# Filler matmuls on the tensor engine to keep its clock up through phase changes (sampling hand-over, start and end of sampling, before the down projection)

A Trainium2 kernel in raw Bass, reviewed for correctness before it was run.

## The reference

~~~python
import numpy as np
import jax
import jax.numpy as jnp
def _softmax(x, axis=-1):
    return jax.nn.softmax(x, axis=axis)
def _gelu(x):
    return jax.nn.gelu(x, approximate=True)
def _silu(x):
    return jax.nn.silu(x)
def _sigmoid(x):
    return jax.nn.sigmoid(x)
def _layernorm(x, axis=-1, eps=1e-05):
    m = jnp.mean(x, axis=axis, keepdims=True)
    v = jnp.var(x, axis=axis, keepdims=True)
    return (x - m) / jnp.sqrt(v + eps)
def _scatter_add(tgt, idx, src, axis=0):
    return tgt.at[idx].add(src)
def _segment_sum(src, seg, n):
    return jax.ops.segment_sum(src, seg, n)
kernel_name = 'mk_xattn_ffn_d2_seqx_r4_f63f3b'
def setup_inputs(seed: int=0):
    np.random.seed(seed)
    _w = jnp.asarray
    def _rec_inputs():
        import jax
        import jax.numpy as jnp
        _rk = jax.random.key(seed)
        x = -0.000125 + 0.9999 * jax.random.normal(jax.random.fold_in(_rk, 1), (32, 128, 256), jnp.float32)
        _lenS = 128 - jax.random.randint(jax.random.fold_in(_rk, 7), (32,), 0, max(1, 128 // 4) + 1, jnp.int32)
        _lenS2 = 128 - jax.random.randint(jax.random.fold_in(_rk, 8), (32,), 0, max(1, 128 // 4) + 1, jnp.int32)
        _ctx_1024P = jax.random.normal(jax.random.fold_in(_rk, 11), (32, 16, 256), jnp.float32)
        _ctx_1024c = jax.random.dirichlet(jax.random.fold_in(_rk, 511), 0.3 * jnp.ones((16,), jnp.float32), (32, 128))
        _ctx_1024t = jnp.einsum('bsk,bkd->bsd', _ctx_1024c, _ctx_1024P)
        _ctx_1024t = _ctx_1024t * jax.lax.rsqrt(jnp.mean(jnp.square(_ctx_1024t)) + 1e-12) * 0.953939
        ctx_1024 = -1.52775e-05 + 0.999936 * (_ctx_1024t + 0.3 * jax.random.normal(jax.random.fold_in(_rk, 611), (32, 128, 256), jnp.float32))
        return (x, ctx_1024)
    x, ctx_1024 = _rec_inputs()
    def _L0_xattn_setup():
        import jax, jax.numpy as jnp
        import numpy as np
        import math
        B, L, D, H = (8, 1024, 256, 16)
        DK = D // H
        FACTOR = 1
        def _linear(x, W, b):
            return jnp.einsum('bld,od->blo', x, W) + b
        rng = jax.random.key(seed)
        ks = jax.random.split(rng, 11)
        s = 0.02
        return {'query': jax.random.normal(ks[0], (B, L, D), jnp.float32), 'key': jax.random.normal(ks[1], (B, L, D), jnp.float32), 'value': jax.random.normal(ks[2], (B, L, D), jnp.float32), 'Wq': jax.random.normal(ks[3], (D, D), jnp.float32) * s, 'bq': jax.random.normal(ks[4], (D,), jnp.float32) * s, 'Wk': jax.random.normal(ks[5], (D, D), jnp.float32) * s, 'bk': jax.random.normal(ks[6], (D,), jnp.float32) * s, 'Wv': jax.random.normal(ks[7], (D, D), jnp.float32) * s, 'bv': jax.random.normal(ks[8], (D,), jnp.float32) * s, 'Wo': jax.random.normal(ks[9], (D, D), jnp.float32) * s, 'bo': jax.random.normal(ks[10], (D,), jnp.float32) * s}
    _L0_xattn_all = _L0_xattn_setup()
    _L0_xattn_in = {k: v for k, v in _L0_xattn_all.items() if k in ('Wq', 'bq', 'Wk', 'bk', 'Wv', 'bv', 'Wo', 'bo')}
    del _L0_xattn_all
    def _L0_ffn_setup():
        import jax, jax.numpy as jnp
        import numpy as np
        B, N, D = (4, 512, 256)
        SPARSITY = 0.01
        key = jax.random.key(seed)
        k1, k2, k3 = jax.random.split(key, 3)
        x = jax.random.normal(k1, (B, N, D), dtype=jnp.float32)
        spatial = jax.random.normal(k2, (D, D), dtype=jnp.float32) * 0.02
        freq = jnp.fft.fft(spatial, axis=-1)
        k = int(D * SPARSITY)
        mag = jnp.abs(freq)
        kth = jax.lax.top_k(mag, k)[0][:, -1:]
        w_sparse = jnp.where(mag >= kth, freq, 0.0 + 0j)
        bias = jax.random.normal(k3, (D,), dtype=jnp.float32) * 0.01
        return {'x': x, 'w_freq_real': jnp.real(w_sparse).astype(jnp.float32), 'w_freq_imag': jnp.imag(w_sparse).astype(jnp.float32), 'bias': bias}
    _L0_ffn_all = _L0_ffn_setup()
    _L0_ffn_in = {k: v for k, v in _L0_ffn_all.items() if k in ('w_freq_real', 'w_freq_imag', 'bias')}
    del _L0_ffn_all
    def _L1_xattn_setup():
        import jax, jax.numpy as jnp
        import numpy as np
        H, P = (16, 4)
        B, L, D = (2, 1024, 256)
        rng = jax.random.key(seed)
        ks = jax.random.split(rng, 12)
        w = lambda k, shape, s=0.02: jax.random.normal(k, shape, jnp.float32) * s
        return {'query': jax.random.normal(ks[0], (B, L, D), jnp.float32), 'key': jax.random.normal(ks[1], (B, L, D), jnp.float32), 'value': jax.random.normal(ks[2], (B, L, D), jnp.float32), 'w_qk': w(ks[3], (D, 2 * D)), 'b_qk': jnp.zeros((2 * D,), jnp.float32), 'w_value': w(ks[4], (D, D)), 'b_value': jnp.zeros((D,), jnp.float32), 'w_off': w(ks[5], (D, H * P * 2)), 'b_off': w(ks[6], (H * P * 2,), 0.3), 'w_attw': w(ks[7], (D, H * P)), 'b_attw': jnp.zeros((H * P,), jnp.float32), 'w_out': w(ks[8], (D, D)), 'b_out': jnp.zeros((D,), jnp.float32)}
    _L1_xattn_all = _L1_xattn_setup()
    _L1_xattn_in = {k: v for k, v in _L1_xattn_all.items() if k in ('w_qk', 'b_qk', 'w_value', 'b_value', 'w_off', 'b_off', 'w_attw', 'b_attw', 'w_out', 'b_out')}
    del _L1_xattn_all
    def _L1_ffn_setup():
        import jax, jax.numpy as jnp
        import numpy as np
        BLOCK = 32
        W_BITS = 4
        ACT_BITS = 16
        def act_qdq(x):
            qmax = 2.0 ** (ACT_BITS - 1) - 1.0
            scale = jnp.maximum(jnp.max(jnp.abs(x)) / qmax, 1e-12)
            return jnp.clip(jnp.round(x / scale), -qmax - 1.0, qmax) * scale
        def fixed_qdq_u16(x):
            scale = 1.0 / 65536.0
            return jnp.clip(jnp.round(x / scale), 0.0, 65535.0) * scale
        def lpbq_dequant(w):
            O, I = w.shape
            qmax = 2.0 ** (W_BITS - 1) - 1.0
            wb = w.reshape(O, I // BLOCK, BLOCK)
            s = jnp.maximum(jnp.max(jnp.abs(wb), axis=-1, keepdims=True) / qmax, 1e-12)
            wq = jnp.clip(jnp.round(wb / s), -qmax - 1.0, qmax) * s
            return wq.reshape(O, I)
        key = jax.random.key(seed)
        k1, k2, k3, k4 = jax.random.split(key, 4)
        B, S, H, I = (2, 1024, 256, 768)
        x = jax.random.normal(k1, (B, S, H), jnp.float32)
        w_gate = jax.random.normal(k2, (I, H), jnp.float32) * 0.02
        w_up = jax.random.normal(k3, (I, H), jnp.float32) * 0.02
        w_down = jax.random.normal(k4, (H, I), jnp.float32) * 0.02
        return {'x': x, 'w_gate': w_gate, 'w_up': w_up, 'w_down': w_down}
    _L1_ffn_all = _L1_ffn_setup()
    _L1_ffn_in = {k: v for k, v in _L1_ffn_all.items() if k in ('w_gate', 'w_up', 'w_down')}
    del _L1_ffn_all
    return {'x': x, 'ctx_1024': ctx_1024, 'L0_xattn_Wq': _L0_xattn_in['Wq'], 'L0_xattn_bq': _L0_xattn_in['bq'], 'L0_xattn_Wk': _L0_xattn_in['Wk'], 'L0_xattn_bk': _L0_xattn_in['bk'], 'L0_xattn_Wv': _L0_xattn_in['Wv'], 'L0_xattn_bv': _L0_xattn_in['bv'], 'L0_xattn_Wo': _L0_xattn_in['Wo'], 'L0_xattn_bo': _L0_xattn_in['bo'], 'L0_ffn_w_freq_real': _L0_ffn_in['w_freq_real'], 'L0_ffn_w_freq_imag': _L0_ffn_in['w_freq_imag'], 'L0_ffn_bias': _L0_ffn_in['bias'], 'L1_xattn_w_qk': _L1_xattn_in['w_qk'], 'L1_xattn_b_qk': _L1_xattn_in['b_qk'], 'L1_xattn_w_value': _L1_xattn_in['w_value'], 'L1_xattn_b_value': _L1_xattn_in['b_value'], 'L1_xattn_w_off': _L1_xattn_in['w_off'], 'L1_xattn_b_off': _L1_xattn_in['b_off'], 'L1_xattn_w_attw': _L1_xattn_in['w_attw'], 'L1_xattn_b_attw': _L1_xattn_in['b_attw'], 'L1_xattn_w_out': _L1_xattn_in['w_out'], 'L1_xattn_b_out': _L1_xattn_in['b_out'], 'L1_ffn_w_gate': _L1_ffn_in['w_gate'], 'L1_ffn_w_up': _L1_ffn_in['w_up'], 'L1_ffn_w_down': _L1_ffn_in['w_down']}
def reference(x, ctx_1024, L0_xattn_Wq, L0_xattn_bq, L0_xattn_Wk, L0_xattn_bk, L0_xattn_Wv, L0_xattn_bv, L0_xattn_Wo, L0_xattn_bo, L0_ffn_w_freq_real, L0_ffn_w_freq_imag, L0_ffn_bias, L1_xattn_w_qk, L1_xattn_b_qk, L1_xattn_w_value, L1_xattn_b_value, L1_xattn_w_off, L1_xattn_b_off, L1_xattn_w_attw, L1_xattn_b_attw, L1_xattn_w_out, L1_xattn_b_out, L1_ffn_w_gate, L1_ffn_w_up, L1_ffn_w_down):
    import jax
    import jax.numpy as jnp
    def _L0_xattn_ref(query, key, value, Wq, bq, Wk, bk, Wv, bv, Wo, bo):
        import jax, jax.numpy as jnp
        import numpy as np
        import math
        B, L, D, H = (8, 1024, 256, 16)
        DK = D // H
        FACTOR = 1
        def _linear(x, W, b):
            return jnp.einsum('bld,od->blo', x, W) + b
        Bx, Lx, _ = query.shape
        Q = _linear(query, Wq, bq).reshape(Bx, Lx, H, DK).transpose(0, 2, 1, 3)
        K = _linear(key, Wk, bk).reshape(Bx, Lx, H, DK).transpose(0, 2, 1, 3)
        V = _linear(value, Wv, bv).reshape(Bx, Lx, H, DK).transpose(0, 2, 1, 3)
        Qf = jnp.fft.rfft(Q, axis=2)
        Kf = jnp.fft.rfft(K, axis=2)
        corr = jnp.fft.irfft(Qf * jnp.conj(Kf), n=Lx, axis=2)
        corr_mean = corr.mean(axis=-1)
        top_k = max(1, int(FACTOR * math.log(Lx + 1)))
        top_k = min(top_k, Lx)
        top_w, top_idx = jax.lax.top_k(corr_mean, top_k)
        top_w = jax.nn.softmax(top_w, axis=-1)
        pos = jnp.arange(Lx)
        out = jnp.zeros_like(V)
        for i in range(top_k):
            gidx = (pos[None, None, :] - top_idx[:, :, i, None]) % Lx
            rolled = jnp.take_along_axis(V, gidx[..., None], axis=2)
            out = out + top_w[:, :, i, None, None] * rolled
        out = out.transpose(0, 2, 1, 3).reshape(Bx, Lx, D)
        out = _linear(out, Wo, bo)
        return out
    def _L0_ffn_ref(x, w_freq_real, w_freq_imag, bias):
        import jax, jax.numpy as jnp
        import numpy as np
        B, N, D = (4, 512, 256)
        SPARSITY = 0.01
        w = jax.lax.complex(w_freq_real, w_freq_imag)
        x_freq = jnp.fft.fft(x, axis=-1)
        y_freq = jnp.einsum('bnd,do->bno', x_freq, w)
        y = jnp.real(jnp.fft.ifft(y_freq, axis=-1))
        return y + bias
    def _L1_xattn_ref(query, key, value, w_qk, b_qk, w_value, b_value, w_off, b_off, w_attw, b_attw, w_out, b_out):
        import jax, jax.numpy as jnp
        import numpy as np
        H, P = (16, 4)
        B, L, D = value.shape
        Dh = D // H
        _qk = query @ w_qk + b_qk
        v = (value @ w_value + b_value).reshape(B, L, H, Dh).transpose(0, 2, 1, 3)
        off = (query @ w_off + b_off).reshape(B, L, H, P, 2)
        attw = jax.nn.softmax((query @ w_attw + b_attw).reshape(B, L, H, P), axis=-1)
        ref_y = jnp.linspace(0.0, 1.0, L)
        sx = jnp.clip(off[..., 0], 0.0, 1.0)
        sy = jnp.clip(ref_y[None, :, None, None] + off[..., 1], 0.0, 1.0)
        ix = ((sx + 1.0) * L - 1.0) * 0.5
        iy = ((sy + 1.0) * 1.0 - 1.0) * 0.5
        x0 = jnp.floor(ix)
        fx = ix - x0
        x0i = x0.astype(jnp.int32)
        x1i = x0i + 1
        m0 = ((x0i >= 0) & (x0i < L)).astype(v.dtype)
        m1 = ((x1i >= 0) & (x1i < L)).astype(v.dtype)
        y0 = jnp.floor(iy)
        fy = iy - y0
        hy = jnp.where(y0 == 0.0, 1.0 - fy, 0.0) + jnp.where(y0 == -1.0, fy, 0.0)
        tr = lambda a: a.transpose(0, 2, 1, 3)
        def gather(idx):
            idxc = jnp.clip(idx, 0, L - 1).reshape(B, H, L * P, 1)
            return jnp.take_along_axis(v, idxc, axis=2).reshape(B, H, L, P, Dh)
        val0 = gather(tr(x0i))
        val1 = gather(tr(x1i))
        wx0 = tr((1.0 - fx) * m0 * hy)
        wx1 = tr(fx * m1 * hy)
        sampled = val0 * wx0[..., None] + val1 * wx1[..., None]
        out = jnp.einsum('bhlpd,bhlp->blhd', sampled, tr(attw)).reshape(B, L, D)
        return out @ w_out + b_out
    def _L1_ffn_ref(x, w_gate, w_up, w_down):
        import jax, jax.numpy as jnp
        import numpy as np
        BLOCK = 32
        W_BITS = 4
        ACT_BITS = 16
        def act_qdq(x):
            qmax = 2.0 ** (ACT_BITS - 1) - 1.0
            scale = jnp.maximum(jnp.max(jnp.abs(x)) / qmax, 1e-12)
            return jnp.clip(jnp.round(x / scale), -qmax - 1.0, qmax) * scale
        def fixed_qdq_u16(x):
            scale = 1.0 / 65536.0
            return jnp.clip(jnp.round(x / scale), 0.0, 65535.0) * scale
        def lpbq_dequant(w):
            O, I = w.shape
            qmax = 2.0 ** (W_BITS - 1) - 1.0
            wb = w.reshape(O, I // BLOCK, BLOCK)
            s = jnp.maximum(jnp.max(jnp.abs(wb), axis=-1, keepdims=True) / qmax, 1e-12)
            wq = jnp.clip(jnp.round(wb / s), -qmax - 1.0, qmax) * s
            return wq.reshape(O, I)
        x = act_qdq(x)
        up = act_qdq(x @ lpbq_dequant(w_up).T)
        gate = act_qdq(x @ lpbq_dequant(w_gate).T)
        sig = fixed_qdq_u16(jax.nn.sigmoid(gate))
        gate = act_qdq(gate * sig)
        o = act_qdq(gate * up)
        return o @ lpbq_dequant(w_down).T
    x = x + _L0_xattn_ref(_layernorm(x, axis=-1), ctx_1024, ctx_1024, L0_xattn_Wq, L0_xattn_bq, L0_xattn_Wk, L0_xattn_bk, L0_xattn_Wv, L0_xattn_bv, L0_xattn_Wo, L0_xattn_bo)
    x = x + _L0_ffn_ref(_layernorm(x, axis=-1), L0_ffn_w_freq_real, L0_ffn_w_freq_imag, L0_ffn_bias)
    x = x + _L1_xattn_ref(_layernorm(x, axis=-1), ctx_1024, ctx_1024, L1_xattn_w_qk, L1_xattn_b_qk, L1_xattn_w_value, L1_xattn_b_value, L1_xattn_w_off, L1_xattn_b_off, L1_xattn_w_attw, L1_xattn_b_attw, L1_xattn_w_out, L1_xattn_b_out)
    x = x + _L1_ffn_ref(_layernorm(x, axis=-1), L1_ffn_w_gate, L1_ffn_w_up, L1_ffn_w_down)
    return x
_drawn_inputs = setup_inputs
def setup_inputs(seed=0):
    import zlib
    import numpy as np
    out = dict(_drawn_inputs(seed))
    spreads = {'L1_xattn_b_qk': (0.0, 0.1),
     'L1_xattn_b_value': (0.0, 0.432),
     'L1_xattn_b_attw': (0.0, 0.8),
     'L1_xattn_b_out': (0.0, 0.1)}
    factors = {'L0_xattn_bq': 8.0,
     'L0_xattn_bk': 8.0,
     'L0_xattn_bv': 8.0,
     'L0_xattn_bo': 2.693,
     'L0_ffn_bias': 6.238,
     'L1_xattn_w_off': 3.045,
     'L1_xattn_b_off': 3.019,
     'L1_xattn_w_attw': 8.0}
    for name, (base, spread) in spreads.items():
        noise = np.random.default_rng([zlib.crc32(name.encode()), seed]).standard_normal(out[name].shape)
        drawn = base * np.exp(spread * noise) if base else spread * noise
        out[name] = jnp.asarray(drawn.astype(out[name].dtype))
    for name, factor in factors.items():
        out[name] = (out[name] * factor).astype(out[name].dtype)
    return out
~~~

## The kernel before

This version passed the check below.

Parts that the change does not touch are left out, as marked.

~~~python
from contextlib import ExitStack
import numpy as np
import concourse.bass as bass
from concourse import mybir
F32 = mybir.dt.float32
BF16 = mybir.dt.bfloat16
I16 = mybir.dt.int16
U16 = mybir.dt.uint16
U32 = mybir.dt.uint32
ALU = mybir.AluOpType
ACT = mybir.ActivationFunctionType
AX = mybir.AxisListType
B, L, D = 32, 128, 256
H, DH = 16, 16
DC = D // 128
NP = 4
TOPK = 4
I = 768
IC = I // 128
WBLK = 32
QUAD = 4
NQ = B // QUAD
GRP = 8
HP = H * NP
STRIPE = 32
SIDES = 2 * NP
SLOTS = 4
TURN = 16
PAIRS = NQ * TURN
RING = 8
SUMS = PAIRS // 2
JH = L // 2
LN_EPS = 1e-5
LN_PARTS = {
# ... lines 35 to 40 left out
TICKS = S5 + B + 2 * GRP
FOLD_TICKS = [48, 50, 52, 54, 57, 59]
GW_TICKS = list(range(S4 + 6, S4 + 24, 2))
DEQ_TICKS = [t for t in range(8, 60) for _ in range(1 if t % 8 in (4, 6, 7) or t < 22 or t >= S3 else 2)
             if not (t < 22 and t % 8 in (4, 6, 7))][:B]
HALVES = 2 * NQ
NS = 11
UPS = 3 * NQ
MAGIC = 1.5 * 2.0 ** 23
QMAX = 32767.0
WMAX = 7.0
DEQ = 2 * 3 * I * D // 128 // B
# ... lines 53 to 97 left out
BIASES = [("bq", D), ("bk", D), ("bv", D), ("bo", D), ("bf", D), ("bout", D), ("bval", D),
          ("boff", 2 * HP), ("batt", HP)]
NBIAS = sum(n for _, n in BIASES)
BAT = {}
# ... lines 102 to 130 left out
def build(nc, x, ctx_in, wq, wk, wv, wo, bq, bk, bv, bo, wfr, wfi, bf, wval, bval, woff, boff,
# ... lines 132 to 135 left out
    up_far = nc.dram_tensor("up_far", (128, NQ, IC, QUAD * L), F32, kind="Internal").ap()
    with ExitStack() as ctx:
        def sem(name):
            return ctx.enter_context(nc.semaphore(name))
        def sb(name, shape, dt=F32, scope=ctx):
            return scope.enter_context(nc.sbuf_tensor(name, shape, dt))
        pair = [ctx.enter_context(nc.psum_tensor(f"pair{i}", [128, 2, 512], F32)) for i in range(4)]
        bank = [pair[i // 2][:, i % 2, :] for i in range(8)]
        big = sb("big", [128, 7, 128])
        FWD, SAME, CROSS, MA, MB, INV, IDN = (big[:, i, :] for i in range(7))
# ... lines 146 to 205 left out
        BP = NBIAS // 16
# ... lines 207 to 315 left out
        down_mm, up_mm, down_done, hat_done, taken = (
            sem("down_mm"), sem("up_mm"), sem("down_done"), sem("hat_done"), sem("taken"))
        attT_copied, out_mm, x3_done, vz_clear, vz_ready = (
            sem("attT_copied"), sem("out_mm"), sem("x3_done"), sem("vz_clear"), sem("vz_ready"))
        parts_clear, summed = sem("parts_clear"), sem("summed")
        def at_seq(b):
            return bass.ds(b * L, L) if not isinstance(b, int) else slice(b * L, (b + 1) * L)
        def at_tokens(t):
            return bass.ds(t * QUAD * L, QUAD * L) if not isinstance(t, int) else slice(t * QUAD * L, (t + 1) * QUAD * L)
        def gate_half(h):
            return wide[:, :, h * 256:(h + 1) * 256]
# ... lines 327 to 346 left out
        def keep_rows(engine, g, u):
            engine.wait_ge(parts_turned, g * 2 + u + 1)
            for n in range(SLOTS):
                out_rows = rows[:, at(g * 2 + u), n, :].rearrange("p o t -> p (o t)")
                if u == 0:
                    nc.scalar.activation(out_rows, bank[4 + n], ACT.Copy).then_inc(rows_kept[0], 1)
                else:
                    nc.vector.tensor_copy(out_rows, bank[4 + n]).then_inc(rows_kept[1], 1)
        block = ctx.enter_context(nc.Block())
        XL = B // 8
        @block.sync
        def _(sp):
# ... lines 359 to 389 left out
            for t in range(NQ):
                for j in range(3):
                    sp.wait_ge(up_stored[j], 16 * (t + 1))
                if t == 2:
                    sp.wait_ge(g2_done, HALVES)
                if t >= 3:
                    sp.wait_ge(up_whole, 2 * (t - 2))
# ... lines 397 to 403 left out
        def _(pool):
# ... lines 405 to 471 left out
            def sum_points(k):
                n = last_of_sum(k)
                pool.wait_ge(hat_done, n + 1)
                nc.gpsimd.tensor_tensor(hat[:, n % RING, :], hat[:, (n - 2) % RING, :], hat[:, n % RING, :], ALU.add).then_inc(summed, 1)
            edge(0)
# ... lines 477 to 503 left out
            for t in range(2):
                widen(t, t, NQ)
            for h in range(HALVES):
                if sig_engine(h) == 2:
                    whole_sigmoid(h)
# ... lines 509 to 511 left out
        def _(act):
            for i, src in enumerate((bq, bk, bv, bo, bf, bout, bval)):
                act.dma_start(brow[16 * i:16 * (i + 1), :], src.rearrange("(p n) -> p n", n=16)).then_inc(load_b, 16)
            for k in range(2):
                act.dma_start(brow[112 + 4 * k:116 + 4 * k, :], boff.rearrange("(p n k) -> k p n", k=2, n=16)[k],
                              allow_slow_non_contiguous=True).then_inc(load_b, 16)
            act.dma_start(brow[120:124, :], batt.rearrange("(p n) -> p n", n=16)).then_inc(load_b, 16)
            act.dma_start(big[:], c_big).then_inc(load_c, 16)
# ... lines 520 to 557 left out
            def keep_fold(i):
                act.wait_ge(fold_mm, i + 1)
                if i < 2:
                    nc.scalar.activation(pqT[:, i], bank[4 + i][:].rearrange("p (c o) -> p c o", c=DC), ACT.Copy).then_inc(fold_copied, 1)
                else:
                    nc.scalar.activation(fold[:], bank[6][:].rearrange("p (c o) -> p c o", c=DC), ACT.Copy).then_inc(fold_copied, 1)
            def keep_gw(i):
                act.wait_ge(gw_turned, i + 1)
                nc.scalar.activation((wgT, wuT, wdT)[i // 3][:].rearrange("p c o -> p (c o)")[:, (i % 3) * 512:(i % 3 + 1) * 512],
                                     bank[i % 2][:], ACT.Copy).then_inc(gw_kept, 1)
            def copy_oT(b, s):
# ... lines 569 to 577 left out
            def copy_tr3(b, s):
                act.wait_ge(tr3_done, b + 1)
                if late(b, 2):
                    act.wait_ge(mm3_done, b - 1)
                else:
                    act.wait_ge(mm2_done, B - 1 + b)
                nc.scalar.activation(tr_sb[:, s].rearrange("p c t -> p (c t)"), bank[s][:, 0:D], ACT.Copy).then_inc(tr3_copied, 1)
# ... lines 585 to 588 left out
            def keep_v(b, s):
# ... lines 590 to 592 left out
                if j == 0 and g >= 2:
                    act.wait_ge(wstep, (g - 2) * NS + 4)
                    act.wait_ge(logit_ready, g - 1)
                nc.scalar.activation(off[:, g % 2, j, :], bank[2 + s][:, D:D + 3 * HP], ACT.Copy).then_inc(off_kept, 1)
            def keep_w63():
                act.wait_ge(w63_turned, 1)
# ... lines 599 to 649 left out
            def sample_act(n):
                for i in range(2):
                    act.wait_ge(down_mm, 2 * n + i + 1)
                    if n >= 2:
                        act.wait_ge(hat_done, n - 1)
                    nc.scalar.activation(down[n % 2][:, i, :], bank[6 + i], ACT.Relu).then_inc(down_done, 1)
                if n >= TURN and n % TURN == 4:
# ... lines 657 to 659 left out
            def keep_attT(q, c):
# ... lines 661 to 663 left out
                nc.scalar.activation(attT[:, c, :], bank[4 + c][:], ACT.Copy).then_inc(attT_copied, 1)
            for n in range(PAIRS):
                sample_act(n)
            keep_attT(NQ - 1, 1)
# ... lines 668 to 700 left out
            whole_gate(0)
            for h in range(HALVES):
                if h + 1 < HALVES:
                    whole_gate(h + 1)
                sigmoid(h)
# ... lines 706 to 709 left out
            def whole_up(h):
# ... lines 711 to 713 left out
                if h >= 4:
                    act.wait_ge(o_done, h - 3)
                nc.scalar.activation(upq[:, h % 4], ups[:, t % 3, :, h % 2 * 256:(h % 2 + 1) * 256], ACT.Copy, scale=unit[:, 2, 3:4]).then_inc(up_whole, 1)
            def whole_g2(h):
                if h >= 4:
                    act.wait_ge(o_done, h - 3)
                nc.scalar.activation(g2q[:, h % 4], gate_half(h), ACT.Copy, scale=unit[:, 3, 3:4]).then_inc(g2_whole, 1)
            act.wait_ge(unit_step, 1 + 3 * 5)
            act.wait_ge(g2_done, HALVES)
            whole_up(0)
            whole_up(1)
            for j in range(3):
                act.wait_ge(up_stored[j], 16 * NQ)
            act.wait_ge(unit_step, 1 + 4 * 5)
            for h in range(HALVES):
                whole_g2(h)
                if h + 2 < HALVES:
                    whole_up(h + 2)
            def round_o(b, s):
# ... lines 733 to 738 left out
        def _(pe):
# ... lines 740 to 749 left out
            def transform(b, s):
# ... lines 751 to 755 left out
                for c in range(DC):
                    mm(bank[s][:, c * 128:(c + 1) * 128], xn[:, b % 4, c * 128:(c + 1) * 128], FWD, start=True, stop=True)
                for c in range(DC):
                    last = mm(bank[s][:, D + c * 128:D + (c + 1) * 128], c_sb[:, b, c * 128:(c + 1) * 128], FWD,
                              start=True, stop=True)
                last.then_inc(ft_done, 1)
            def project(b, s):
# ... lines 763 to 766 left out
                if late(b, 2):
                    pe.wait_ge(prod_done, b - 1)
                    pe.wait_ge(v_copied, b - 1)
                mm(bank[2 + s][:], dc3, bias3[:, BAT["bq"]:BAT["bq"] + 2 * D], start=True, stop=False)
                for i in range(2):
                    for c in range(DC):
                        mm(bank[2 + s][:, i * D:(i + 1) * D], ft_sb[:, s, i * DC + c, :], wT[:, i, c, :],
                           start=False, stop=(i == 1 and c == DC - 1))
                mm(bank[4 + s][:, 0:D], dc3, bias3[:, BAT["bv"]:BAT["bv"] + D], start=True, stop=False)
                for c in range(DC):
                    last = mm(bank[4 + s][:, 0:D], ft_sb[:, s, DC + c, :], wT[:, 2, c, :], start=False, stop=(c == DC - 1))
                last.then_inc(proj_done, 1)
            def roll_pe(g, k):
                cols = slice(g * L, (g + 1) * L)
                if k == 0:
                    pe.wait_ge(sab_done, (g + 1) * GRP)
                    if g:
                        pe.wait_ge(wcol_done, g)
                    mm(bank[6][:, 0:L], sab[:, 0, cols], MA, start=True, stop=False)
                    mm(bank[6][:, 0:L], sab[:, 1, cols], MB, start=False, stop=True).then_inc(corr_done, 1)
                if k == 1:
                    pe.wait_ge(wrow_done, g + 1)
                    nc.tensor.transpose(bank[6][:, L:2 * L], wrow[:, g, :], IDN).then_inc(wtr_done, 1)
                if k == 2:
                    pe.wait_ge(wcol_done, g + 1)
                    if g:
                        pe.wait_ge(what_done, g)
                    mm(bank[7][:, 0:L], SAME, wcol[:, cols], start=True, stop=True)
                    mm(bank[7][:, L:2 * L], CROSS, wcol[:, cols], start=True, stop=True).then_inc(what_mm, 1)
            def inverse(b, s):
                pe.wait_ge(mixed, b + 1)
                if late(b, 2):
                    pe.wait_ge(oT_copied, b - 1)
                else:
                    pe.wait_ge(ft_copied, B)
                for c in range(DC):
                    last = mm(bank[s][:, c * 128:(c + 1) * 128], mix[:, b % 4, c * 128:(c + 1) * 128], INV, start=True, stop=True)
                last.then_inc(inv_done, 1)
            def project_out(b, s):
                pe.wait_ge(oT_copied, b + 1)
                if late(b, 2):
                    pe.wait_ge(x1_done, b - 1)
                else:
                    pe.wait_ge(prod_done, B - 1 + b)
                mm(bank[2 + s][:, 0:D], ones3, bias3[:, BAT["bo"]:BAT["bo"] + D], start=True, stop=False)
                for c in range(DC):
                    last = mm(bank[2 + s][:, 0:D], oT[:, s, c, :], wT[:, 3, c, :], start=False, stop=(c == DC - 1))
                last.then_inc(wo_done, 1)
            C_, S_, NS_, CD, NSD = (four[:, k] for k in range(5))
            wr, wi = fnat[:, 0], fnat[:, 1]
            FOLDS = (((wr, C_), (wi, S_)), ((wi, C_), (wr, NS_)))
            def fold_half(k):
# ... lines 819 to 822 left out
                if i < 2:
                    for n, (w, m) in enumerate(FOLDS[i]):
                        for c in range(DC):
                            last = mm(bank[4 + i][:, kc * D:(kc + 1) * D], w[:, c, kc * 128:(kc + 1) * 128], m[:, c, :],
                                      start=(n == 0 and c == 0), stop=(n == 1 and c == DC - 1))
                else:
                    pe.wait_ge(fold_copied, 2)
                    pe.wait_ge(what_done, B // GRP)
# ... lines 831 to 849 left out
            def turn2(b, s):
                pe.wait_ge(xn2_ready, b + 1)
                if late(b, 2):
                    pe.wait_ge(tr2_copied, b - 1)
                else:
                    pe.wait_ge(fold_copied, 3)
                for c in range(DC):
                    last = nc.tensor.transpose(bank[4 + s][:, c * 128:(c + 1) * 128], xn[:, b % 4, c * 128:(c + 1) * 128], IDN)
                last.then_inc(tr2_done, 1)
            def frequency_ffn(b, s):
                pe.wait_ge(tr2_copied, b + 1)
                if late(b, 2):
                    pe.wait_ge(x2_done, b - 1)
                mm(bank[6 + s][:, 0:D], ones3, bias3[:, BAT["bf"]:BAT["bf"] + D], start=True, stop=False)
                for c in range(DC):
                    last = mm(bank[6 + s][:, 0:D], tr_sb[:, s, c, :], fold[:, c, :], start=False, stop=(c == DC - 1))
                last.then_inc(mm2_done, 1)
            def turn3(b, s):
                pe.wait_ge(xn3_ready, b + 1)
                if late(b, 2):
                    pe.wait_ge(tr3_copied, 3 * (b - 1))
                else:
                    pe.wait_ge(gw_kept, 9)
                for i, src in enumerate((xn[:, b % 4, :], c_sb[:, b, :])):
# ... lines 874 to 876 left out
                last.then_inc(tr3_done, 1)
            def project3(b, s):
                pe.wait_ge(tr3_copied, 3 * (b + 1))
                if late(b, 2):
                    pe.wait_ge(v_kept, b - 1)
                    pe.wait_ge(off_kept, b - 1)
                else:
                    pe.wait_ge(x1_done, B)
                    pe.wait_ge(l1_laid, 2)
                mm(bank[2 + s][:, 0:D + 3 * HP], ones3, bias3[:, BAT["bval"]:BAT["bval"] + D + 3 * HP], start=True, stop=False)
                for c in range(DC):
                    mm(bank[2 + s][:, 0:D], cdup[:, s, c, :], wval_sb[:, c, :], start=False, stop=False)
                for c in range(DC):
                    last = mm(bank[2 + s][:, D:D + 3 * HP], tr_sb[:, s, c, :], wl1[:, c, :], start=False, stop=(c == DC - 1))
                last.then_inc(mm3_done, 1)
            def turn_parts(g, u):
                pe.wait_ge(lo_done, g + 1)
                if u:
                    pe.wait_ge(rows_kept[0], (g + 1) * SLOTS)
                elif late(g, 1):
                    pe.wait_ge(rows_kept[1], g * SLOTS)
                else:
                    pe.wait_ge(x2_done, B)
                pe.wait_ge(parts_clear, 1)
                for n in range(SLOTS):
                    for b in range(QUAD):
                        last = mm(bank[4 + n][:, b * L:(b + 1) * L], turned_parts[:, u * QUAD + b, n], idn16[:],
                                  start=(b == 0), stop=(b == QUAD - 1))
                last.then_inc(parts_turned, 1)
            def values63(p):
                if p >= 2:
                    pe.wait_ge(v63_kept, 2 * (p - 1))
                else:
                    pe.wait_ge(tr3_copied, 3 * B)
                o = bank[p % 2][:, 0:D]
                mm(o, ones3, bias3[:, BAT["bval"]:BAT["bval"] + D], start=True, stop=False)
                for c in range(DC):
                    last = mm(o, ctx63[:, c, p * 2 * QUAD * H:(p + 1) * 2 * QUAD * H], wval_sb[:, c, :], start=False, stop=(c == DC - 1))
                last.then_inc(v63_mm, 1)
            def turn_w63():
                pe.wait_ge(w63_ready, B // GRP)
                pe.wait_ge(v63_kept, NQ)
                for g in range(B // GRP):
                    last = nc.tensor.transpose(bank[0][:, g * 128:(g + 1) * 128], w63[:, g * 128:(g + 1) * 128], IDN)
                last.then_inc(w63_turned, 1)
            def tick_pe(g, j):
                b = lagging(g, j, 0)
                if b is not None:
                    turn3(b, j % 2)
                b = lagging(g, j, 1)
                if b is not None:
                    project3(b, (j - 1) % 2)
                if is_group(g - 2) and j in (2, 4):
                    turn_parts(g - 2, j // 4)
                if g == B // GRP and j == 1:
                    for p in range(NQ // 2):
                        values63(p)
                if g == B // GRP and j == 6:
                    turn_w63()
            for t in range(TICKS):
                nth(t, 0, transform)
                nth(t, 1, project)
                for k, lag in enumerate((11, 16, 18)):
                    if 0 <= t - lag < B and (t - lag) % GRP == 0:
                        roll_pe((t - lag) // GRP, k)
                nth(t, S3 + 2, inverse)
                nth(t, S3 + 3, project_out)
                if t in FOLD_TICKS:
                    fold_half(FOLD_TICKS.index(t))
                nth(t, S4, turn2)
                nth(t, S4 + 1, frequency_ffn)
                if t in GW_TICKS:
                    turn_gw(GW_TICKS.index(t))
                if t >= S5:
                    tick_pe((t - S5) // GRP, (t - S5) % GRP)
            def up_sides(n):
                if n >= 2:
                    pe.wait_ge(hat_done, n - 1)
                for i in range(2):
                    q, c, r, pp, a, m, g = tile_of(n, i)
                    last = mm(bank[m], sel[g:g + 32, pp, 0, :], rows[g:g + 32, q, c * 2 + a, :], start=True, stop=True)
                last.then_inc(up_mm, 1)
            def down_sides(n):
                for i in range(2):
                    q, c, r, pp, a, m, g = tile_of(n, i)
                    if n:
                        pe.wait_ge(down_done, 2 * n + i - 1)
                    mm(bank[6 + i], sel[g:g + 32, pp, 1, :], rows[g:g + 32, q, c * 2 + a, :], start=True, stop=True).then_inc(down_mm, 1)
            def take(k):
                if k % 4 == 0:
                    pe.wait_ge(vz_ready, k // 2 + 2)
                n = last_of_sum(k)
                for tile in ([n] if k < SUMS - 2 else [n - 2, n]):
                    if k < SUMS - 2:
                        pe.wait_ge(summed, k + 1)
                    else:
                        pe.wait_ge(hat_done, tile + 1)
                    for b in range(QUAD):
                        for i in range(2):
                            q, c, r, pp, a, m, g = tile_of(tile, i)
                            h = c * 128 + 32 * m
                            last = mm(bank[4 + c][32 * m:32 * m + 32, b * 128:(b + 1) * 128], vz[:, r, b, h:h + 32],
                                      hat[:, tile % RING, i * QUAD * L + b * 128:i * QUAD * L + (b + 1) * 128],
                                      start=False, stop=(k % 4 >= 2 and tile == n and b == QUAD - 1), skip_group_check=True)
                last.then_inc(taken, 1)
            def project_att(q, i):
                pe.wait_ge(attT_copied, 2 * q + 2)
                if i:
                    pe.wait_ge(x3_done, 2 * q + 1)
                mm(bank[5][:].rearrange("p (b d) -> p b d", b=2), ones3,
                   bias3[:, BAT["bout"]:BAT["bout"] + D].unsqueeze(1).broadcast_to([3, 2, D]), start=True, stop=False)
                for b in range(2):
                    for c in range(DC):
                        last = mm(bank[5][:, b * D:(b + 1) * D], attT[:, c, (2 * i + b) * L:(2 * i + b + 1) * L], wout_sb[:, c, :],
                                  start=False, stop=(b == 1 and c == DC - 1))
                last.then_inc(out_mm, 1)
            def clear_att(q, c):
                if c == 0:
                    pe.wait_ge(edge_ready, 2 * q + 2)
                if q:
                    pe.wait_ge(attT_copied, 2 * (q - 1) + c + 1)
                    if c == 1:
                        pe.wait_ge(x3_done, 2 * q)
                mm(bank[4 + c], v63m[:, c * 128:(c + 1) * 128], w63m[:].rearrange("p b t -> p (b t)"),
                   start=True, stop=True).then_inc(edge_used, 1)
            def sample_pe(n):
                q, t = n // TURN, n % TURN
                up_sides(n)
                if n + 1 < PAIRS:
                    down_sides(n + 1)
                if t in (4, 13):
                    clear_att(q, t // 8)
                if n >= 5 and n % 2 == 1:
                    take((n - 5) // 2)
                if q and t in (6, 10):
                    project_att(q - 1, t // 10)
            pe.wait_ge(w63_kept, 2)
            pe.wait_ge(rows_kept[1], SLOTS * B // GRP)
            down_sides(0)
            for n in range(PAIRS):
                sample_pe(n)
            take(SUMS - 2)
            take(SUMS - 1)
            project_att(NQ - 1, 0)
            project_att(NQ - 1, 1)
            pe.wait_ge(attT_copied, 2 * NQ)
            def spread_peak(n):
                pe.wait_ge(peak_col, n + 1)
                nc.tensor.transpose(bank[0][:, 0:128], unit[:, n, 0:1].broadcast_to([128, 128]), IDN).then_inc(peak_spread, 1)
            spread_peak(0)
            def turn_xq(b, s):
                pe.wait_ge(xq_ready, b + 1)
                if late(b, 2):
                    pe.wait_ge(xq_kept, b - 1)
                for c in range(DC):
                    last = nc.tensor.transpose(bank[s][:, c * 128:(c + 1) * 128], xn[:, s, c * 128:(c + 1) * 128], IDN)
                last.then_inc(xq_turned, 1)
            def hidden(t, s):
                pe.wait_ge(xqs_ready, t + 1)
                for oc in range(IC):
                    if late(t, 1):
                        pe.wait_ge(hid_kept, (t - 1) * IC + oc + 1)
                    for c in range(DC):
                        last = mm(bank[2 + oc][:], wgT[:, c, oc * 128:(oc + 1) * 128], xqs[:, s, c, :], start=(c == 0), stop=(c == DC - 1))
                    last.then_inc(hid_mm, 1)
            def gate_quad(t, u):
                if before_last(t):
                    for k in range(QUAD):
                        turn_xq((t + 1) * QUAD + k, k % 2)
                hidden(t, u)
            for k in range(QUAD):
                turn_xq(k, k % 2)
            by_quad(pe, gate_quad)
            def up_pair(p):
                t, j = p // 3, p % 3
                if j == 0:
                    pe.wait_ge(xqs_ready, NQ + t + 1)
                if t:
                    pe.wait_ge(up_kept, p - 2)
                else:
                    pe.wait_ge(hid_kept, (NQ - 1) * IC + 2 * j + 2)
                for oc in (2 * j, 2 * j + 1):
                    for c in range(DC):
                        last = mm(bank[2 + oc], wuT[:, c, oc * 128:(oc + 1) * 128], xqs[:, t % 2, c, :], start=(c == 0), stop=(c == DC - 1))
                    last.then_inc(hid_mm, 1)
            for p in range(UPS):
                if p == 2:
                    pe.wait_ge(xq_kept, B)
                    spread_peak(1)
                up_pair(p)
            spread_peak(2)
            spread_peak(3)
            def down_product(b, s):
                pe.wait_ge(o_whole, b + 1)
                if late(b, 2):
                    pe.wait_ge(y_done, b - 1)
                for ic in range(IC):
                    last = mm(bank[s][:, 0:D], hid[:, s, ic, :], wdT[:, ic, :], start=(ic == 0), stop=(ic == IC - 1))
                last.then_inc(down_out, 1)
            pe.wait_ge(up_kept, UPS)
            spread_peak(4)
            staggered(pe, B, [(0, down_product)])
        @block.vector
        def _(dve):
            V = nc.vector
            def moments(b, n):
                V.bn_stats(stats[:, at(b), :].rearrange("p o s -> p (o s)"), x_sb[:, at(b), :].rearrange("p o d -> p (o d)")).then_inc(bn_done[n], 1)
            def split_biases():
                dve.wait_ge(load_b, 16 * 10)
                split3 = [bpart[:, k, :] for k in range(3)]
                V.tensor_copy(split3[0], brow[:]).then_inc(bias_split, 1)
                dve.wait_ge(bias_split, 1)
                V.tensor_tensor(bres[:], brow[:], split3[0], ALU.subtract).then_inc(bias_split, 1)
                dve.wait_ge(bias_split, 2)
                V.tensor_copy(split3[1], bres[:]).then_inc(bias_split, 1)
                dve.wait_ge(bias_split, 3)
                V.tensor_tensor(split3[2], bres[:], split3[1], ALU.subtract).then_inc(bias_split, 1)
            def ln_variance(n, part):
                p = LN_PARTS[n][part]
                me, ve, mo, vo = (stats[:, p, k] for k in (1, 2, 4, 5))
                r0, r1, r2, r3, r4 = (lnt[:, k, p] for k in range(5))
                dve.wait_ge(bn_done[n], p.stop)
                k = 6 * ln_before(n, part)
                V.tensor_tensor(r0, me, mo, ALU.add).then_inc(ln_step, 1)
                V.tensor_tensor(r1, me, mo, ALU.subtract).then_inc(ln_step, 1)
                V.tensor_tensor(r2, ve, vo, ALU.add).then_inc(ln_step, 1)
                dve.wait_ge(ln_step, k + 2)
                V.scalar_tensor_tensor(r3, r1, 0.25, r1, ALU.mult, ALU.mult).then_inc(ln_step, 1)
                dve.wait_ge(ln_step, k + 4)
                V.scalar_tensor_tensor(r2, r2, 1.0 / D, r3, ALU.mult, ALU.add).then_inc(ln_step, 1)
                dve.wait_ge(ln_step, k + 5)
                V.tensor_scalar(r4, r2, LN_EPS, None, ALU.add).then_inc(ln_step, 1)
            def ln_finish(n, part):
                p = LN_PARTS[n][part]
                dve.wait_ge(half_set, 3)
                dve.wait_ge(pow_done, ln_before(n, part) + 1)
                V.scalar_tensor_tensor(nmr[:, p], lnt[:, 0, p], -0.5, rstd[:, p], ALU.mult, ALU.mult).then_inc(ln_ready, 1)
                dve.wait_ge(ln_ready, ln_before(n, part) + 1)
            def normalise(b, s, ready):
                V.tensor_scalar(xn[:, b % 4, :], x_sb[:, at(b), :].rearrange("p o d -> p (o d)"), rstd[:, at(b)], nmr[:, at(b)],
                                ALU.mult, ALU.add).then_inc(ready, 1)
            def first_moments(b):
                if b % XL == 0:
                    dve.wait_ge(load_x[b // XL], 16)
                moments(b, 1)
            split_biases()
# ... lines 1123 to 1126 left out
            V.tensor_copy(small[:], small_f[:]).then_inc(small_cast, 1)
            V.tensor_copy(idn16[:], IDN).then_inc(small_cast, 1)
            ln_finish(1, 0)
            def dequantise(b, s):
# ... lines 1131 to 1134 left out
                first = (b - s) * (DEQ // 2)
                w = (flat[:, first:first + DEQ] if isinstance(b, int) else flat[:, bass.ds(first, DEQ)]).rearrange("p (n k) -> p n k", k=WBLK)
                peaks, scale, inverse = (dsc[:, j, :] for j in range(3))
                def spread(a):
                    return a.unsqueeze(2).broadcast_to([128, DEQ // WBLK, WBLK])
                if s == 0:
                    if b == 0:
                        dve.wait_ge(load_g, 48)
                    after(0)
                    V.tensor_reduce(peaks, w, AX.X, ALU.max, apply_absolute_value=True).then_inc(deq_step, 1)
                    after(1)
                    V.tensor_scalar(scale, peaks, 1.0 / WMAX, 1e-12, ALU.mult, ALU.max).then_inc(deq_step, 1)
# ... lines 1147 to 1149 left out
                    V.tensor_tensor(w, w, spread(inverse), ALU.mult).then_inc(deq_step, 1)
                else:
                    after(0)
                    V.tensor_scalar(w, w, MAGIC, MAGIC, ALU.add, ALU.subtract).then_inc(deq_step, 1)
# ... lines 1154 to 1202 left out
            def product_a(b, s):
                dve.wait_ge(what_done, b // GRP + 1)
                dve.wait_ge(v_copied, b + 1)
                if late(b, 4):
                    dve.wait_ge(inv_done, b - 3)
                else:
                    dve.wait_ge(proj_done, B - 1 + b // 2)
                V.tensor_tensor(mix[:, b % 4, :].rearrange("p (h d) -> p h d", h=H),
# ... lines 1211 to 1226 left out
            def norm2(b, s):
                if late(b, 4):
                    dve.wait_ge(tr2_done, b - 3)
                else:
                    dve.wait_ge(ft_done, B)
                normalise(b, s, xn2_ready)
            def norm3(b, s):
                if late(b, 4):
                    dve.wait_ge(tr3_done, b - 3)
                else:
                    dve.wait_ge(tr2_done, B - 3 + b)
                normalise(b, s, xn3_ready)
            def sampling_weights(g, j):
# ... lines 1240 to 1251 left out
                if j == 1:
                    dve.wait_ge(off_kept, (g + 1) * GRP)
                    after(0)
                    V.tensor_reduce(ts[:, 0, :].rearrange("p (b h) -> p b h", b=GRP), att4, AX.X, ALU.max).then_inc(wstep, 1)
# ... lines 1256 to 1322 left out
            def sample_dve(n):
                dve.wait_ge(up_mm, n + 1)
                dve.wait_ge(down_done, 2 * n + 2)
                if n >= RING:
                    dve.wait_ge(taken if n % 4 >= 2 else summed, (n - RING) // 4 * 2 + n % 2 + 1)
                V.scalar_tensor_tensor(hat[:, n % RING, :], pair[n % 2][:].rearrange("p i t -> p (i t)"), 0.0,
                                       down[n % 2][:].rearrange("p i t -> p (i t)"), ALU.max, ALU.min).then_inc(hat_done, 1)
                q, t = n // TURN, n % TURN
                if q and t in (7, 11):
# ... lines 1332 to 1346 left out
            def two_ends(q, i, k):
                dve.wait_ge(x3_done, 2 * q + i + 1)
                two = q * QUAD + 2 * i
                V.tensor_reduce(ends[:, k, at(two, 2)], x_sb[:, at(two, 2), :], AX.X, (ALU.max, ALU.min)[k]).then_inc(ends_done, 1)
            for n in range(PAIRS):
                sample_dve(n)
                if n == PAIRS - 2:
                    ln_variance(4, 0)
            for i in range(2):
# ... lines 1356 to 1371 left out
            dve.wait_ge(ends_done, B + 4)
            V.tensor_reduce(peak[:, 0, 0:1], ends[:], AX.XY, ALU.max, apply_absolute_value=True).then_inc(ends_done, 1)
            def make_unit(n, count):
                V.tensor_reduce(unit[:, n, 0:1], peak[:, n, 0:count], AX.X, ALU.max).then_inc(peak_col, 1)
# ... lines 1376 to 1391 left out
                elif n == 3:
                    V.tensor_tensor(unit[:, 5, 4:5], unit[:, 3, 2:3], unit[:, 2, 2:3], ALU.mult).then_inc(unit_step, 1)
                else:
                    V.tensor_copy(unit[:, 6, n:n + 1], unit[:, n, 2:3]).then_inc(unit_step, 1)
                dve.wait_ge(unit_step, k + 5)
# ... lines 1397 to 1408 left out
            def peak_gate(t):
                dve.wait_ge(hid_kept, (t + 1) * IC)
                V.tensor_reduce(peak[:, 1, at(t)], wide[:, :, at_tokens(t)], AX.XY, ALU.max, apply_absolute_value=True).then_inc(hid_peak, 1)
            def quantise_quad(t):
                for k in range(QUAD + 1):
# ... lines 1414 to 1427 left out
            def peak_up(p):
                dve.wait_ge(up_kept, p + 1)
                V.tensor_reduce(peak[:, 2, p:p + 1], up_stage[:, p % 3], AX.XY, ALU.max, apply_absolute_value=True).then_inc(up_peak, 1)
            def whole_sigmoid(h):
                sig_free(dve, h)
# ... lines 1433 to 1436 left out
            def peak_gated(h):
                dve.wait_ge(g2_done, h + 1)
                V.tensor_reduce(peak[:, 3, h:h + 1], gate_half(h), AX.XY, ALU.max, apply_absolute_value=True).then_inc(g2_peak, 1)
            for h in range(HALVES):
                for p in ups_before(h):
                    peak_up(p)
# ... lines 1443 to 1446 left out
                if h >= 2:
                    peak_gated(h - 2)
            gated(HALVES - 1)
            dve.wait_ge(up_peak, UPS)
            make_unit(2, UPS)
            peak_gated(HALVES - 2)
            peak_gated(HALVES - 1)
            dve.wait_ge(g2_peak, HALVES)
            make_unit(3, HALVES)
            def hidden_product(h):
                dve.wait_ge(up_whole, h + 1)
                dve.wait_ge(g2_whole, h + 1)
                V.tensor_tensor(gate_half(h), upq[:, h % 4], g2q[:, h % 4], ALU.mult).then_inc(o_done, 1)
            def peak_product(h):
                dve.wait_ge(o_done, h + 1)
                V.tensor_reduce(peak[:, 4, h:h + 1], gate_half(h), AX.XY, ALU.max, apply_absolute_value=True).then_inc(o_peak, 1)
            for h in range(HALVES + 1):
                if h < HALVES:
                    hidden_product(h)
                if h:
                    peak_product(h - 1)
            dve.wait_ge(o_peak, HALVES)
            make_unit(4, HALVES)
            def whole_hidden(b, s):
                dve.wait_ge(o_round, b + 1)
# ... lines 1472 to 1479 left out
_INS = ["x", "ctx_1024", "L0_xattn_Wq", "L0_xattn_Wk", "L0_xattn_Wv", "L0_xattn_Wo", "L0_xattn_bq", "L0_xattn_bk",
# ... lines 1481 to 1483 left out
def kernel(**inputs):
# ... lines 1485 to 1489 left out
    for name, a in named:
        arrays[f"in_{name}_dram"] = a
        args.append(nc.dram_tensor(f"in_{name}_dram", a.shape, mybir.dt.from_np(a.dtype), kind="ExternalInput").ap())
    args.append(nc.dram_tensor("out_0_dram", (B, L, D), F32, kind="ExternalOutput").ap())
# ... lines 1494 to 1496 left out
~~~

## The change

The change keeps the tensor engine active where it would otherwise idle long enough for its clock gate to fall back to half rate. `keep_busy` issues matmuls of `idn16` against one finished slice of `rows` into a PSUM bank that is free at that moment, and `keep_rest` does the same from `wdT` before the down projection. The results are never read. Waits on `off_kept`, `hat_done` and `o_done` place the fillers after the last reader of their bank and close to the work that follows.

~~~diff
--- before.py
+++ after.py
@@ -918,8 +918,11 @@
                 pe.wait_ge(v63_kept, NQ)
                 for g in range(B // GRP):
                     last = nc.tensor.transpose(bank[0][:, g * 128:(g + 1) * 128], w63[:, g * 128:(g + 1) * 128], IDN)
                 last.then_inc(w63_turned, 1)
+            def keep_busy(n, place):
+                for _ in range(n):
+                    mm(place, idn16[:], rows[:, 0, 0, :], start=True, stop=True)
             def tick_pe(g, j):
                 b = lagging(g, j, 0)
                 if b is not None:
                     turn3(b, j % 2)
@@ -930,10 +933,16 @@
                     turn_parts(g - 2, j // 4)
                 if g == B // GRP and j == 1:
                     for p in range(NQ // 2):
                         values63(p)
+                if g == B // GRP and j == 5:
+                    pe.wait_ge(off_kept, B)
+                    keep_busy(14, bank[3])
                 if g == B // GRP and j == 6:
                     turn_w63()
+                    keep_busy(28, bank[3])
+                if g == B // GRP + 1 and j == 7:
+                    keep_busy(8, bank[3])
             for t in range(TICKS):
                 nth(t, 0, transform)
                 nth(t, 1, project)
                 for k, lag in enumerate((11, 16, 18)):
@@ -1003,8 +1012,10 @@
                 q, t = n // TURN, n % TURN
                 up_sides(n)
                 if n + 1 < PAIRS:
                     down_sides(n + 1)
+                if n < 8:
+                    keep_busy(4 if n < 5 else 2, bank[5])
                 if t in (4, 13):
                     clear_att(q, t // 8)
                 if n >= 5 and n % 2 == 1:
                     take((n - 5) // 2)
@@ -1018,8 +1029,10 @@
             take(SUMS - 2)
             take(SUMS - 1)
             project_att(NQ - 1, 0)
             project_att(NQ - 1, 1)
+            pe.wait_ge(hat_done, PAIRS)
+            keep_busy(36, bank[3])
             pe.wait_ge(attT_copied, 2 * NQ)
             def spread_peak(n):
                 pe.wait_ge(peak_col, n + 1)
                 nc.tensor.transpose(bank[0][:, 0:128], unit[:, n, 0:1].broadcast_to([128, 128]), IDN).then_inc(peak_spread, 1)
@@ -1065,16 +1078,21 @@
                     spread_peak(1)
                 up_pair(p)
             spread_peak(2)
             spread_peak(3)
+            def keep_rest():
+                for _ in range(16):
+                    mm(bank[3], wdT[:, 0, 0:128], wdT[:].rearrange("p c o -> p (c o)")[:, 0:512], start=True, stop=True)
             def down_product(b, s):
                 pe.wait_ge(o_whole, b + 1)
                 if late(b, 2):
                     pe.wait_ge(y_done, b - 1)
                 for ic in range(IC):
                     last = mm(bank[s][:, 0:D], hid[:, s, ic, :], wdT[:, ic, :], start=(ic == 0), stop=(ic == IC - 1))
                 last.then_inc(down_out, 1)
             pe.wait_ge(up_kept, UPS)
+            pe.wait_ge(o_done, HALVES - 2)
+            keep_rest()
             spread_peak(4)
             staggered(pe, B, [(0, down_product)])
         @block.vector
         def _(dve):
~~~

## The check

The check is the build for the chip, then a run in the instruction-level simulator with its race detector on. The run must end, and the outputs must be finite and agree with the reference within bounds. The ways it can end:

A. it passes
B. a data race: two accesses to the same memory (SBUF, PSUM or DRAM) that nothing orders, a PSUM bank conflict among them
C. a semaphore race: a wait that different increments can meet, or an increment or clear that is not ordered with a wait and can change what the wait sees
D. deadlock or hang: instructions wait on each other for ever, whether the build finds the cycle, the simulator stops, or the run times out
E. NaN or inf turns up in an output or on the way
F. wrong values: finite, but they differ from the reference by more than the check allows
G. a read of memory that was never written or still holds another tile's data, or an access out of bounds
H. the build refuses the kernel: no space, an operand or instruction that the hardware rules do not allow, or a check of the builder such as low-precision accumulation
I. the chip stops the program with an error

## The review, before the run

The fillers produce nothing that is consumed. The risks are a scratch bank still being read, an operand not yet written or already replaced, a new wait that closes a cycle, and an operand rule.

**Bank 3 at g=4, j=5.** The last earlier writer is `project3(31, 1)` at g=4, j=0, into `bank[2 + s]`. Its readers are the value copy and the offset copy of `keep_v`. The only new guard is `pe.wait_ge(off_kept, B)`; `v_kept` is waited only up to 30.

The offset copy is the last line of `keep_v` on ACT, and the value copy appears to sit in the omitted lines just above it. ACT order would then cover both. The old kernel also never waited for `v_kept` 32 before `up_sides(1)` overwrote banks 2 and 3. It relied on later events such as `w63_kept`. If another engine read the values, this would be a race, so this place deserves the least trust.

**Bank 3 at j=6 and at g=5, j=7.** `turn_w63` uses bank 0 and `turn_parts(3, ·)` uses banks 4 to 7. The next writer of bank 3 is `up_sides(1)` on the same engine. The last tick is S5+47, so g=5, j=7 is reached.

**Bank 5 for n < 8.** DVE's last `keep_rows` read is closed by `pe.wait_ge(rows_kept[1], SLOTS * B // GRP)`, which is 16. ACT's is closed by the `rows_kept[0]` wait in `turn_parts(3, 1)`.
- `take(0)` and `take(1)` at n=5 and n=7 consume tiles 0–3. These have c=0 and go to bank 4.
- The filler's `start=True` clears written-bits in its own 2 KiB bank only, as the Trainium skill's PSUM page states, so bank 4's open sums survive.
- Bank 5 is next written by `clear_att(0, 1)` at n=13, a full-bank `start=True` matmul, before `take(4)`.
- `project_att` needs q ≥ 1.

**Bank 3 after sampling.** DVE's last `hat` read, n=127, is of `pair[1]`, banks 2 and 3. `pe.wait_ge(hat_done, PAIRS)` waits for 128, one increment per pair. The bank is then rewritten by `hidden` with `start=True` on PE. The pending x3 read is of bank 5.

**Bank 3 in `keep_rest`.** `pe.wait_ge(up_kept, UPS)` covers all 24 pair copies. `spread_peak` and `down_product` use only banks 0 and 1.

**Operand `rows[:, 0, 0, :]`.** ACT writes it in `keep_rows(act, 0, 0)`, and PE already waited `rows_kept[0] >= 4` at g=2, j=4. All 128 partitions and 512 columns are written.

The 36 late fillers extend its lifetime past `up_sides(127)`. If its space is reused by gate buffers, their writers wait on `hid_mm`, `xq_turned` or `peak_spread`. PE raises all of these after the fillers. The allocation lines are hidden, so this is only nearly closed.

**Operand `wdT`.** It is covered by the earlier `gw_kept` 9 wait. Flattened it has 6 × 256 = 1536 columns, so `0:512` fits.

**Deadlock.** PE has no work between the `off_kept` wait and `turn_w63`, which needs `w63_ready` 4. That comes from group 3's weights, for which DVE waits `off_kept` 32 anyway. `hat_done` 128 was already waited in `take(SUMS - 1)`. `o_done` 14 needs units 2 and 3, whose spreads precede the wait. ACT and DVE then reach 16 without PE, because `spread_peak(4)` is needed only after `o_peak` 16.

**Semaphores.** In the code shown, each new wait watches a counter raised by one engine, never cleared, with totals 32, 128 and 16.

**Shapes, dtypes, numerics.** The stationary operand is 128×128, the moving one 128×512, and the output one full bank. `rows` already feeds matmuls with `sel`, and its size points to bf16 like `idn16`. No result is read, so output values do not change.

Chances: A 93%, B 3%, C 0.5%, D 1%, E 0.3%, F 0.5%, G 0.7%, H 0.8%, I 0.2%.
Forecast: A

## The result

The version passed the check. It also gave the right result on a Trainium2 chip.

## An earlier try

An earlier version of this change read memory that it had not written, or went out of bounds:

~~~text
RuntimeError: Attempt to read data for sbuf tensor wuT (id: 21) accessed memory that's potentially conflicting with
  - upq (line 141, 
~~~

From that version to this one:

~~~diff
--- before.py
+++ after.py
@@ -1075,19 +1075,19 @@
             for p in range(UPS):
                 if p == 2:
                     pe.wait_ge(xq_kept, B)
                     spread_peak(1)
                 up_pair(p)
             spread_peak(2)
             spread_peak(3)
             def keep_rest():
                 for _ in range(16):
-                    mm(bank[3], wdT[:, 0, 0:128], wuT[:, 0, 0:512], start=True, stop=True)
+                    mm(bank[3], wdT[:, 0, 0:128], wdT[:].rearrange("p c o -> p (c o)")[:, 0:512], start=True, stop=True)
             def down_product(b, s):
                 pe.wait_ge(o_whole, b + 1)
                 if late(b, 2):
                     pe.wait_ge(y_done, b - 1)
                 for ic in range(IC):
                     last = mm(bank[s][:, 0:D], hid[:, s, ic, :], wdT[:, ic, :], start=(ic == 0), stop=(ic == IC - 1))
                 last.then_inc(down_out, 1)
             pe.wait_ge(up_kept, UPS)
             pe.wait_ge(o_done, HALVES - 2)
~~~

## Which parts matter

Each of these was run through the same check:

- the change without its part at lines 934 to 936 (from `if g == B // GRP and j == 6:`) of the kernel before: passed the check

## Why

The fillers' results are never read, so the change can fail through the banks they overwrite, the operands they read, the waits they add, or an operand rule of the build. Each new wait watches a counter that work already under way raises.

**Operand of `keep_rest`.** The earlier try decides this place. It read `wuT[:, 0, 0:512]` and was refused: "Attempt to read data for sbuf tensor wuT (id: 21) accessed memory that's potentially conflicting with" `upq`. Given the shared memory that the message reports, the order in the code puts the read after writes to `upq`.
- The last shown reader of `wuT` is `up_pair`, and `keep_rest` comes after it.
- `keep_rest` also waits `pe.wait_ge(o_done, HALVES - 2)`, which is 14. `hidden_product(13)` has then run, and it waits `dve.wait_ge(up_whole, h + 1)`.
- So at least 14 `whole_up` copies into `upq` are done before the filler reads.

The final version reads `wdT[:].rearrange("p c o -> p (c o)")[:, 0:512]`. `keep_gw` wrote it, and `turn3` had already waited `gw_kept` 9. It must still be intact, because `down_product` reads `wdT[:, ic, :]` afterwards. Its 6 × 256 = 1536 columns hold the slice.

**Operand `rows[:, 0, 0, :]`.** The part `u == 0` of group 0 is written on ACT with `rows_kept[0]`. PE waits for that count in `turn_parts`, before the first filler. The 36 late fillers are its last readers. The layout lines are left out, so the passing run is what shows that nothing had taken its bytes by then.

**Bank 3 in the ticks.** `pe.wait_ge(off_kept, B)` waits for all 32 offset copies, each the last shown line of `keep_v`. The run without the part at lines 934 to 936 also passed, so the remaining fillers do not lean on that wait. That run takes fillers and wait away together, so it does not show whether the wait is needed. Keeping the fillers and dropping only the wait: not run.

**Bank 5 for `n < 8`.** `pe.wait_ge(rows_kept[1], SLOTS * B // GRP)` is 16, which is 4 groups times 4 slots, and it stands before `down_sides(0)`. `clear_att(0, 1)` at n = 13 then rewrites the whole bank with `start=True`, later on the same engine. Any earlier sum kept in bank 5 would have been destroyed by that clear in the kernel before, which passed. The Trainium skill's PSUM page limits what a first matmul clears to its own bank, so the sums in bank 4 stand. A filler aimed at `bank[4]` after `clear_att(0, 0)` at n = 4 would overwrite the bank that holds `take`'s open sums (not run).

**Bank 3 after sampling and in `keep_rest`.** `pe.wait_ge(hat_done, PAIRS)` is 128, one increment per `sample_dve`, so DVE has finished with `pair[1]`. `hidden` later restarts the bank with `start=(c == 0)`. In `keep_rest`, `up_kept` at `UPS` (24) stands before the filler, and `spread_peak` and `down_product` use only banks 0 and 1.

**Progress.** `o_done` 14 is reachable while PE waits. `spread_peak(2)` and `spread_peak(3)` stand before that wait in code order, and `spread_peak(4)` feeds only what follows `o_peak` 16.

The evidence does not settle whether each single wait is necessary, nor whether the fillers keep the clock up. No timing is shown.

## On a chip

This version also gave the right result on a Trainium2 chip, so for it the question of correctness is not left to the simulator. A pass of either kind does not show the purpose: that idle gaps make the clock gate fall back to half rate rests on the Trainium skill's page on TensorE, and no timing is shown.

## The review in hindsight

The forecast was right. The deciding step was to treat each filler as a bank overwrite plus an operand read, and to find for each bank the last reader's counter and, where the bank is used again, the next `start=True` writer. The sums for `off_kept` 32, `rows_kept[1]` 16, `hat_done` 128 and `o_done` 14 all hold.

One step was thin. For `wdT` the review says "It is covered by the earlier `gw_kept` 9 wait." That shows the tensor had been written, not that it still held its data so late in the kernel. The earlier try failed on exactly that second question, with `wuT`, which would have satisfied the same `gw_kept` argument. The missing line was in view: `down_product` reads `wdT[:, ic, :]` after `keep_rest`. The review did ask the lifetime question for `rows`, and rightly called the answer only nearly closed.

The place named as least trusted, bank 3 at g=4, j=5, did not fail. The run without that part passed too, but it removes the fillers with the wait and so says little about the wait itself.

## What to carry to other kernels

When a change adds reads whose values do not matter, check the operand's lifetime at both ends: a wait on its writer's counter shows it was written, and that its bytes have not been given away needs a separate check, such as a later real reader with no write in between, the memory layout, or a wait that holds the next writer of those bytes until the added read is done. Here `wuT` was refused because `upq` shares its memory, while `wdT`, which the next phase still reads, passed. For the scratch bank, find the last reader's counter before the filler and, if the bank is read again, a full `start=True` write before that read, and recall that a first matmul clears the written-bits of its own bank only.
